# A change to a kernel

A Trainium2 kernel in raw Bass. Each change is traced through the code before it is run; then its result is given, and at the end why.

## The inputs

From the reference program:

~~~python
kernel_name = 'mk_gnn_preln_d2_gnn_r8_2c064e'
~~~

The reference program's inputs, by name, type and shape:

~~~text
x: float32 [1250, 512]
src: int32 [20000]
dst: int32 [20000]
L0_gnn_ln1_g: float32 [512]
L0_gnn_ln1_b: float32 [512]
L0_gnn_Wl: float32 [512, 512]
L0_gnn_Wr: float32 [512, 512]
L0_gnn_att: float32 [8, 64]
L0_gnn_gat_bias: float32 [512]
L0_gnn_ln2_g: float32 [512]
L0_gnn_ln2_b: float32 [512]
L0_gnn_W1: float32 [512, 2048]
L0_gnn_b1: float32 [2048]
L0_gnn_W2: float32 [2048, 512]
L0_gnn_b2: float32 [512]
L1_gnn_ln_g: float32 [3, 512]
L1_gnn_ln_b: float32 [3, 512]
L1_gnn_W: float32 [3, 512, 512]
L1_gnn_b: float32 [3, 512]
~~~

## The kernel

This version passes the check below. Parts that the changes do not touch are left out, as marked.

~~~python
from contextlib import ExitStack
import concourse.bass as bass
from concourse import mybir
ALU = mybir.AluOpType
ACT = mybir.ActivationFunctionType
AX = mybir.AxisListType
F32 = mybir.dt.float32
BF16 = mybir.dt.bfloat16
FP16 = mybir.dt.float16
I32 = mybir.dt.int32
F32R = mybir.dt.float32r
P = 128
ROUND = 1.5 * 2.0 ** 23
# ... lines 14 to 17 left out
class Count:
    def __init__(self, sem):
        self.sem, self.value = sem, 0
    def up(self, by=1):
        self.value += by
        return self.sem, by
    def now(self):
        return self.sem, self.value
def over(ap, axis, n):
    shape = list(ap.shape)
    shape.insert(axis, n)
    return ap.unsqueeze(axis).broadcast_to(shape)
# ... lines 30 to 33 left out
def build(nc, ins, out):
    N, D = ins["x"].shape
    E = ins["src"].shape[0]
    HEADS, C = ins["L0_gnn_att"].shape
    F = ins["L0_gnn_W1"].shape[1]
    LAYERS = ins["L1_gnn_W"].shape[0]
    NB = -(-N // P)
    NP = NB * P
    LAST = N - (NB - 1) * P
    KC = D // P
    FC = F // P
    EP = 125
    EJ = E // EP
    LOW = 32
    HIGH = NP // LOW
    HPB = P // LOW
    PACK = 2048
    PAIR = 2 * P
    NG = (E + NB * (PAIR - 1)) // PAIR
    NC = 2 * NG
    SG = P // HEADS
    SK = NC // SG
    RUN = SK * P
# ... lines 57 to 60 left out
    SPLITS = 2
    TW = D + HEADS
    ZRING = 2
    QUAD = 2 * PAIR
# ... lines 65 to 76 stand in the diff
        def sb(name, shape, dt=F32):
            return ctx.enter_context(nc.sbuf_tensor(name, shape, dt))
        left_table = nc.dram_tensor("left_table", (NP, TW), F32, kind="Internal").ap()
        bank = ctx.enter_context(nc.psum_tensor("bank", [P, 8, 512], F32))
# ... lines 81 to 83 left out
        iota = sb("iota", [P, max(NC, EJ)])
        minus_own = sb("minus_own", [P, 1])
        is_head = sb("is_head", [P, HEADS])
        is_run = sb("is_run", [P, SG])
# ... lines 88 to 112 left out
        SIZE = (nc.sbuf_usable_end - arena_at) // 32 * 8
        arena = sb("arena", [P, SIZE])
        class Plan:
            def __init__(self, at, end=SIZE, base=arena):
                self.at, self.end, self.base = at, end, base
            def room(self, words):
                assert self.at + words <= self.end, (self.at, words, self.end)
                self.at += words
                return self.at - words
            def take(self, *shape, dt=F32):
                size = 1
                for n in shape:
                    size *= n
                words = size if dt in (F32, I32) else -(-size // 2)
                at = self.room(words)
                ap = self.base[:, at:at + words]
                if dt is not F32:
                    ap = ap.bitcast(dt)
                if len(shape) > 1:
                    names = " ".join(f"a{i}" for i in range(len(shape)))
                    ap = ap.rearrange(f"p ({names}) -> p {names}", **{f"a{i}": n for i, n in enumerate(shape)})
                return ap
            def rounded(self, name, *shape):
                size = 1
                for n in shape:
                    size *= n
                at = self.room(size)
                t = nc.alloc_sbuf_tensor_at(name, [P, *shape], F32R, offset=arena_at + 4 * at)
                return t[(slice(None),) * (1 + len(shape))]
        W1_AT = SIZE - KC * F
# ... lines 143 to 147 left out
        earlier = plan.take(P)
        src_of = plan.take(NC, dt=I32)
        src_low = plan.take(NC)
        code = plan.take(NC)
        key = plan.take(NC)
# ... lines 153 to 158 left out
        plan = Plan(0, W1_AT - EARLY)
        xr_hi, xr_lo = plan.rounded("xr_hi", NB, D), plan.rounded("xr_lo", NB, D)
        linear = plan.rounded("linear", NB, 2, HEADS)
        after_right = plan.at
        w_left = plan.take(KC, D)
        w_right = plan.take(KC, D)
        trans = [plan.take(KC, P) for _ in range(3)]
        wa = plan.take(2, KC, HEADS)
        att_linear = plan.take(D)
        tile = [plan.take(TW) for _ in range(4)]
        scratch = plan.take(NG * (NB - 1) + NG + 4 * NC)
        ranked = Plan(W1_AT).take(HIGH * EJ)
        in_counts = lambda: Plan(0, NB * NP, counts[:, :, :].rearrange("p b n -> p (b n)"))
        sort = in_counts()
        digit = sort.take(EJ, dt=BF16)
        digits = sort.take(HIGH, EJ, dt=BF16)
# ... lines 175 to 193 stand in the diff
        rows_y = [plan.take(2, D) for _ in range(2)]
        gap_t = plan.take(QUAD)
        hot_t = [plan.rounded(f"hot_t{i}", QUAD) for i in range(2)]
        score = plan.take(NC, HEADS)
        plan = in_counts()
        key_rows = plan.take(SK, P)
# ... lines 200 to 203 left out
        ends = plan.take(4 * SG)
        small = plan.take(9 * SG)
        carry_rows = plan.take(2 * SG)
# ... lines 207 to 217 left out
        hot = [plan.take(P) for _ in range(4)]
# ... lines 219 to 255 left out
        rows3 = [plan.take(D) for _ in range(2)]
        PAD_FROM = LAST // 32 * 32
        R0 = slice(0, EP)
        H8 = slice(0, HEADS)
        edge_view = lambda ap: ap.rearrange("(p j) -> p j", j=EJ)
# ... lines 261 to 263 left out
        at = 0
        for name, n in (("L0_gnn_ln1_g", KC), ("L0_gnn_ln1_b", KC), ("L0_gnn_ln2_g", KC), ("L0_gnn_ln2_b", KC),
                        ("L1_gnn_ln_g", KC * LAYERS), ("L1_gnn_ln_b", KC * LAYERS), ("L0_gnn_b1", FC)):
            vectors[name] = at
            vector_rows.append((name, at, n))
            at += n
        assert at == VECTORS
        column = lambda name, k: columns[:, vectors[name] + k:vectors[name] + k + 1]
# ... lines 272 to 278 stand in the diff
            for _ in range(steps):
                next(program, None)
        def beside(program, steps, j):
            advance(program, (j + 1) * steps // EJ - j * steps // EJ)
# ... lines 283 to 297 left out
        d_again = [sem(f"again{i}_in") for i in range(DEPTH)]
        d_w2 = [sem(f"w2_{i}_in") for i in range(len(W2_PARTS) - 1)]
        d_x2, d_layer_w, d_layer_b, d_out = sem("x_again_in"), sem("layer_w_in"), sem("layer_b_in"), sem("rows_out")
        vo, ao, to, go = count("vector_order"), count("scalar_order"), count("tensor_order"), count("gpsimd_order")
# ... lines 302 to 309 stand in the diff
        att_split, att_weighted, att_folded = count("att_split"), count("att_weighted"), count("att_folded")
        right_hi, right_split = count("right_hi"), count("right_split")
        twice_normed, biased = count("twice_normed"), count("biased")
        x_turned, trans_ready, projected, tile_ready = count("x_turned"), count("trans_ready"), count("projected"), count("tile_ready")
        slots_ready, keys_laid, keys_turned, keys_copied = count("slots_ready"), count("keys_laid"), count("keys_turned"), count("keys_copied")
        halves_ready, z_primed, local_spread, hot_t_ready = count("halves_ready"), count("z_primed"), count("local_spread"), count("hot_t_ready")
        seeded, rows_added, rows_weighted, pair_scored = count("seeded"), count("rows_added"), count("rows_weighted"), count("pair_scored")
        sources_kept, linear_added, targets_kept = count("sources_kept"), count("linear_added"), count("targets_kept")
        scores_laid, scores_turned, ends_laid, ends_summed = count("scores_laid"), count("scores_turned"), count("ends_laid"), count("ends_summed")
        carries_laid, carries_spread, shifted_down, exp_ready = count("carries_laid"), count("carries_spread"), count("shifted_down"), count("exp_ready")
        exp_turned, agg_zero, weights_ready = count("exp_turned"), count("agg_zero"), count("weights_ready")
        message, hot_ready, tile_summed, sums_added = count("message"), count("hot_ready"), count("tile_summed"), count("sums_added")
        edge_hots, pair_counted, counts_copied, counts_apart = count("edge_hots"), count("pair_counted"), count("counts_copied"), count("counts_apart")
        in_degree, den_ready, att_added, att_added_pool = count("in_degree"), count("den_ready"), count("att_added"), count("att_added_pool")
        normed, rows_turned, rows_moved, rows_hi, rows_lo, rest_added = count("normed"), count("rows_turned"), count("rows_moved"), count("rows_hi"), count("rows_lo"), count("rest_added")
# ... lines 325 to 332 left out
        def sync(s):
            s.dma_start(src_in[R0, :], edge_view(ins["src"])).then_inc(d_edges, 16)
            s.dma_start(dst_in[R0, :], edge_view(ins["dst"])).then_inc(d_edges, 16)
            s.dma_start(x_in[:, 0:NB - 1, :], ins["x"][0:(NB - 1) * P, :].rearrange("(b p) d -> p b d", p=P)).then_inc(d_x, 16)
            s.wait_ge(padded.sem, 1)
            s.dma_start(x_in[0:LAST, NB - 1, :], ins["x"][(NB - 1) * P:N, :]).then_inc(d_x, 16)
            for name, at, n in vector_rows:
# ... lines 340 to 342 left out
                s.dma_start(columns_in[at:at + n, :], src.rearrange("(k p) -> k p", p=P)).then_inc(d_vectors, 16)
# ... lines 344 to 348 left out
            for b in range(NB):
                s.wait_ge(tile_ready.sem, 2 * b + 1)
# ... lines 351 to 357 left out
            s.wait_ge(tile_summed.sem, NC)
# ... lines 359 to 389 left out
        def gpsimd(g):
            g.memset(x_in[PAD_FROM:P, NB - 1, :], 0.0).then_inc(*padded.up())
            g.wait_ge(*padded.now())
            g.iota(digits[:, DIGITS_BY_VECTOR:LOW, :], [[1, LOW - DIGITS_BY_VECTOR], [0, EJ]], base=DIGITS_BY_VECTOR, channel_multiplier=0,
                   allow_small_or_imprecise_dtypes=True).then_inc(*digits_low.up())
# ... lines 395 to 397 left out
            g.affine_select(out=ident[:, :], in_=ident[:, :], compare_op=ALU.not_equal, fill=1.0,
                            base=0, pattern=[[-1, P]], channel_multiplier=1)
            g.affine_select(out=earlier, in_=ones[:, :], compare_op=ALU.is_ge, fill=0.0,
                            base=-1, pattern=[[1, P]], channel_multiplier=-1)
            g.iota(iota[:, :], [[1, max(NC, EJ)]], base=0, channel_multiplier=0, allow_small_or_imprecise_dtypes=True)
# ... lines 403 to 408 stand in the diff
            g.wait_ge(d_w, 32)
            g.wait_ge(att_split.sem, 1)
            for p, w in zip(products, (w_left, w_right)):
                g.tensor_tensor(p.rearrange("p (k n) -> p k n", n=D), w, over(att_linear, 1, KC), ALU.mult).then_inc(*att_weighted.up())
            g.wait_ge(d_bias, 32)
            def split_right(b):
                g.wait_ge(right_hi.sem, b + 1)
                g.tensor_tensor(xr_lo[:, b, :], tile[2 * (b % 2) + 1][:, 0:D], as_float(xr_hi[:, b, :]), ALU.subtract)
                g.tensor_tensor(linear[:, b, 1, :], tile[2 * (b % 2) + 1][:, D:TW], as_float(linear[:, b, 0, :]), ALU.subtract).then_inc(*right_split.up())
            steps_done = 0
            for b in range(NB):
                g.wait_ge(twice_normed.sem, b + 1)
                g.tensor_tensor(state[:, b, :], state[:, b, :], gat_bias, ALU.add).then_inc(*biased.up())
                if b % TWO == TWO - 1:
# ... lines 423 to 440 stand in the diff
                    g.indirect_dma_start(out=gathered[n % DEPTH][:, i, :], out_offset=None, in_=left_table,
                                         in_offset=bass.IndirectOffsetOnAxis(ap=src_of[:, c:c + 1], axis=0)).then_inc(landed[n % DEPTH], 16)
            g.wait_ge(slots_ready.sem, 1)
# ... lines 444 to 456 left out
            for b in range(GROUP, NB):
                a3 = agg[:, b, :].rearrange("p (h c) -> p h c", c=C)
                g.tensor_tensor(a3, a3, over(agg_den[:, b, 0:HEADS], 2, C), ALU.mult).then_inc(*go.up())
# ... lines 460 to 471 left out
            for b in range(NB - 1, 0, -1):
                own_columns, before = counts[:, :, b * P:(b + 1) * P], counts[:, :, (b - 1) * P:b * P]
                g.tensor_tensor(own_columns, own_columns, before, ALU.subtract).then_inc(*counts_apart.up())
# ... lines 475 to 482 left out
        def tensor(t):
            def turn(rows_ap, psum, done):
                for k in range(KC):
                    ins_ = t.transpose(bank[:, psum, k * P:(k + 1) * P], rows_ap[:, k * P:(k + 1) * P], ident[:, :])
                ins_.then_inc(*done.up())
            def projections():
# ... lines 489 to 497 left out
                for b in range(NB):
# ... lines 499 to 501 left out
                    for side, w in enumerate((w_left, w_right)):
                        t.wait_ge(trans_ready.sem, b + 1)
                        t.wait_ge(d_w, 32)
                        if b:
                            t.wait_ge(tile_ready.sem, 2 * (b - 1) + side + 1)
# ... lines 507 to 510 left out
                        t.wait_ge(att_folded.sem, 2)
                        for k in range(KC):
                            ins_ = t.matmul(bank[:, 4 + side, 0:HEADS], trans[b % 3][:, k, :], wa[:, side, k, :], start=(k == 0), stop=(k == KC - 1))
                        ins_.then_inc(*projected.up())
# ... lines 515 to 527 stand in the diff
                t.matmul(bank[R0, 6, 0:radix], ones[R0, R0], shifted[R0, 0:radix], start=True, stop=False)
                t.matmul(bank[R0, 6, 0:radix], earlier[R0, R0], per_digit[R0, 0:radix], start=False, stop=True).then_inc(*digit_starts.up())
            t.wait_ge(constants.sem, 1)
            t.wait_ge(d_vectors, 16 * len(vector_rows))
            t.transpose(bank[:, 7, 0:VECTORS], columns_in[0:VECTORS, :], ident[0:VECTORS, 0:VECTORS]).then_inc(*vectors_turned.up())
            projecting = projections()
            digit_sums(LOW)
            advance(projecting, sum(NORM_STEPS) + LOW_STEPS)
            pick(0, EP, EJ, lambda j: beside(projecting, COLUMN_STEPS, j))
            advance(projecting, HIGH_STEPS)
            digit_sums(HIGH)
            t.wait_ge(base_ready.sem, 1)
            t.wait_ge(columns_ready.sem, 1)
            t.matmul(bank[:, 7, 0:HIGH], ones[R0, :], total[R0, 0:HIGH], start=True, stop=True).then_inc(*block_sums.up())
            advance(projecting, PLACE_STEPS)
            pick(1, P, NC, lambda j: None)
            t.wait_ge(keys_laid.sem, 1)
            for k in range(SK):
                ins_ = t.transpose(flat[:, k * P:(k + 1) * P], key_rows[:, k, :], ident[:, :])
            ins_.then_inc(*keys_turned.up())
            def spread_local(m):
                if m == 0:
                    t.wait_ge(halves_ready.sem, 1)
                if m >= 2:
                    t.wait_ge(hot_t_ready.sem, m - 1)
                for q in range(QUAD // P):
                    c = QUAD // P * m + q
                    ins_ = t.matmul(bank[:, 4 + m % 2, q * P:(q + 1) * P], local_half[:, c:c + 1].broadcast_to([P, P]), ident_half, start=True, stop=True)
                ins_.then_inc(*local_spread.up())
            def add_right(n):
                at = t.value_load(block_of[0:1, n:n + 1], min_val=0, max_val=NB - 1)
                t.wait_ge(hot_t_ready.sem, n // 2 + 1)
                t.wait_ge(seeded.sem, n + 1)
                for i in range(2):
                    mine = hot_t[n // 2 % 2][:, (n % 2 * 2 + i) * P:(n % 2 * 2 + i + 1) * P]
                    for part in (xr_hi, xr_lo):
                        ins_ = t.matmul(bank[:, 2 * (n % ZRING) + i, :], mine, part[:, bass.ds(at, 1), :].rearrange("p b n -> p (b n)"),
                                        start=False, stop=(part is xr_lo), skip_group_check=True)
                ins_.then_inc(*rows_added.up())
                for i in range(2):
# ... lines 568 to 572 left out
                    ins_ = t.matmul(bank[:, 6 + c // LINEAR_TILES % 2, at_column:at_column + 2 * HEADS], mine,
                                    linear[:, bass.ds(at, 1), :, :].rearrange("p b w h -> p (b w h)"), start=True, stop=True, skip_group_check=True)
                ins_.then_inc(*linear_added.up())
# ... lines 576 to 578 left out
            t.wait_ge(tile_ready.sem, 2 * NB)
            for k in range(2 * ZRING):
                ins_ = t.matmul(bank[:, k, :], iota_node[:, 0:P], iota_node[:, 0:512], start=True, stop=True)
            ins_.then_inc(*z_primed.up())
            t.wait_ge(right_split.sem, NB)
# ... lines 584 to 588 left out
            for k in range(SK):
                ins_ = t.transpose(flat[:, k * P:(k + 1) * P], score_rows[:, k, :], ident[:, :])
            ins_.then_inc(*scores_turned.up())
            t.wait_ge(ends_laid.sem, 1)
            t.matmul(bank[H8, 6, 0:4 * SG], is_head[:, :], ends, start=True, stop=True).then_inc(*ends_summed.up())
            t.wait_ge(carries_laid.sem, 1)
            t.matmul(bank[:, 6, 128:128 + 2 * SG], to_rows[:, :], carry_rows[H8, :], start=True, stop=True).then_inc(*carries_spread.up())
            t.wait_ge(exp_ready.sem, 1)
            for k in range(SK):
                ins_ = t.transpose(flat[:, k * P:(k + 1) * P], turned[:, k * P:(k + 1) * P], ident[:, :])
            ins_.then_inc(*exp_turned.up())
            for n in range(NG):
# ... lines 601 to 607 left out
                for i in range(2):
# ... lines 609 to 613 left out
                    t.matmul(bank[:, SUMS + n % 2, 0:HEADS + 1], hot[c % 4], weights[:, c, :], start=(i == 0), stop=(i == 1)).then_inc(*tile_summed.up())
                if n:
                    t.wait_ge(counts_copied.sem, n)
                for i in range(2):
                    c = 2 * n + i
                    t.wait_ge(edge_hots.sem, c + 1)
                    for at in range(0, NP, 512):
                        end = min(NP, at + 512)
                        ins_ = t.matmul(flat[:, COUNT_AT + at:COUNT_AT + end], low_hot[c % 4], code_hot[c % 4][:, at:end],
                                        start=(c == 0), stop=(c == NC - 1), skip_group_check=True)
                    if i:
                        ins_.then_inc(*pair_counted.up())
# ... lines 626 to 646 left out
            def hidden_product(n):
# ... lines 648 to 654 left out
                for i, (a, b, k) in enumerate(terms):
                    ins_ = t.matmul(bank[:, s, 0:cols], a[:, k, :], b[:, k, 0:cols], start=(i == 0), stop=(i == len(terms) - 1))
                ins_.then_inc(*hidden_done.up())
            def output_product(n):
# ... lines 659 to 661 left out
                for q, b in enumerate(blocks_of(g0)):
                    rows = rows_in(b)
                    if f == 0 and g0:
                        t.wait_ge(output_added.sem, g0 - GROUP + q + 1)
                    for i, (a, w) in enumerate(three((hidden_hi[s], hidden_lo[s]), (w2_hi[s], w2_lo[s]))):
                        ins_ = t.matmul(bank[0:rows, 2 + q, :], a[:, q * P:q * P + rows], w, start=(f == 0 and i == 0), stop=(f == FC - 1 and i == 2))
                ins_.then_inc(*output_done.up())
# ... lines 669 to 687 left out
            def project_of(i, b):
# ... lines 689 to 694 left out
                for n, (a, w, k) in enumerate(terms):
                    ins_ = t.matmul(bank[:, 6 + s, :], a[:, k, :], w[:, k, :], start=(n == 0), stop=(n == len(terms) - 1))
                ins_.then_inc(*conv_projected.up())
# ... lines 698 to 700 left out
            def convolutions(exact):
                def aggregate(i, b, first, end):
# ... lines 703 to 708 left out
                    for s in range(first, end):
                        t.wait_ge(hw_ready.sem, i * NB + s + 1)
                        for part in (hw_hi, hw_lo):
# ... lines 712 to 714 left out
                            ins_ = t.matmul(bank[0:n, r % SUMS3, :], lhs, rhs, start=(s == 0 and part is hw_hi), stop=(s == NB - 1 and part is hw_lo))
                    if end == NB:
                        ins_.then_inc(*aggregated.up())
# ... lines 718 to 766 left out
        def scalar(a):
# ... lines 768 to 772 left out
            def move_turned(dest, psum, gain, offset):
                for k in range(KC):
                    ins_ = a.activation(dest[:, k, :], bank[:, psum, k * P:(k + 1) * P], ACT.Identity,
                                        bias=column(offset[0], offset[1] + k), scale=column(gain[0], gain[1] + k))
                return ins_
            def one_hot(out_ap, gap_ap, iota_ap, minus_ap):
                a.activation(gap_ap, iota_ap, ACT.Abs, bias=minus_ap).then_inc(*ao.up())
                a.wait_ge(*ao.now())
                return a.activation(out_ap, gap_ap, ACT.Relu, bias=ones[0:iota_ap.shape[0], 0:1], scale=-1.0)
            def projections():
# ... lines 783 to 789 left out
                for b in range(NB):
# ... lines 791 to 793 left out
                    for side in range(2):
# ... lines 795 to 800 left out
                        if b >= 2 and side == 1:
                            a.wait_ge(right_split.sem, b - 1)
                        a.activation(tile[n % 4][:, 0:D], bank[:, 2 + side, :], ACT.Copy)
                        a.activation(tile[n % 4][:, D:TW], bank[:, 4 + side, 0:HEADS], ACT.Copy).then_inc(*tile_ready.up())
                        if side:
                            a.wait_ge(*tile_ready.now())
# ... lines 807 to 821 stand in the diff
                a.activation(x_scale[:, nth, blocks], x_moments[:, nth, blocks, 1], ACT.Sqrt, bias=eps[:, :]).then_inc(*x_rooted[nth].up())
            def x_norm(nth, g):
                a.wait_ge(x_scaled[nth].sem, g + 1)
                for b in range(g * TWO, (g + 1) * TWO):
                    scale, shift = x_scale[:, nth, b:b + 1], x_shift[:, nth, b:b + 1]
                    if nth == 0:
# ... lines 828 to 833 left out
            projecting = projections()
            for t in range(NG2 + 3):
# ... lines 836 to 838 left out
                    x_norm(0, t - 1)
                if 0 <= t - 2 < NG2:
                    x_root(1, t - 2)
                if 0 <= t - 3 < NG2:
# ... lines 843 to 852 stand in the diff
                a.activation(gap_t, bank[:, 4 + m % 2, :], ACT.Abs, bias=minus_own[:, :]).then_inc(*ao.up())
                if m >= 2:
                    a.wait_ge(rows_added.sem, 2 * (m - 1))
# ... lines 856 to 859 left out
            def seed(n):
                at = 2 * (n % ZRING)
# ... lines 862 to 866 left out
                a.activation(bank[:, at:at + 2, :], gathered[n % DEPTH][:, :, 0:D], ACT.Copy).then_inc(*seeded.up())
# ... lines 868 to 882 left out
            def hot_of(c):
                if c >= 4:
                    a.wait_ge(tile_summed.sem, c - 3)
                one_hot(hot[c % 4], gap[c % 4], iota[:, 0:P], minus_local[:, c:c + 1]).then_inc(*hot_ready.up())
            def copy_counts(n):
                at = a.value_load(block_of[0:1, n:n + 1], min_val=0, max_val=NB - 1)
# ... lines 889 to 891 left out
                a.activation(counts[:, :, bass.ds(at * P, P)], flat[:, COUNT_AT:COUNT_AT + NP].rearrange("p (b n) -> p b n", n=P), ACT.Copy).then_inc(*counts_copied.up())
# ... lines 893 to 1063 left out
        def vector(v):
            def averages(rows_ap):
                k = averaged.value
                v.bn_stats(stat[:, k % SLOTS, :], rows_ap).then_inc(*vo.up())
                v.wait_ge(*vo.now())
                v.bn_aggr(moments[:, k % SLOTS, :], stat[:, k % SLOTS, :]).then_inc(*averaged.up())
                return k
            def normalise(k, out_ap, rows_ap):
                v.wait_ge(rooted.sem, k + 1)
# ... lines 1073 to 1087 stand in the diff
                s3 = by_digit(running, radix)
                v.wait_ge((digits_high if radix == HIGH else digits_low).sem, 1)
                v.wait_ge(*vo.now())
                v.tensor_tensor(by_digit(match, radix), over(digit[R0, :], 1, radix), digits[R0, 0:radix, :], ALU.is_equal).then_inc(*vo.up())
                v.wait_ge(*vo.now())
                v.tensor_tensor_scan(running[R0, 0:radix * EJ], match[R0, 0:radix * EJ], match[R0, 0:radix * EJ], 0.0, ALU.add, ALU.max).then_inc(*vo.up())
                v.memset(shifted[R0, 0:1], 0.0).then_inc(*vo.up())
                v.wait_ge(*vo.now())
                v.tensor_copy(total[R0, 0:radix], s3[:, :, EJ - 1]).then_inc(*vo.up())
                v.tensor_copy(shifted[R0, 1:radix], s3[:, 0:radix - 1, EJ - 1]).then_inc(*vo.up())
                v.wait_ge(*vo.now())
                v.tensor_tensor(per_digit[R0, 0:radix], total[R0, 0:radix], shifted[R0, 0:radix], ALU.subtract).then_inc(*digit_counts.up())
            def start_digits(radix):
                v.wait_ge(*digit_counts.now())
                v.wait_ge(digit_starts.sem, digit_counts.value)
                return v.scalar_tensor_tensor(base_of[R0, 0:radix], bank[R0, 6, 0:radix], -1.0, shifted[R0, 0:radix], ALU.add, ALU.subtract)
            def place_edges(radix, by):
                r3 = by_digit(ranked, radix)
                v.wait_ge(*vo.now())
                v.tensor_tensor(r3, by_digit(running, radix), over(base_of[R0, 0:radix], 2, EJ), ALU.add).then_inc(*vo.up())
                v.wait_ge(*vo.now())
                v.tensor_tensor(r3, r3, by_digit(match, radix), ALU.mult).then_inc(*vo.up())
                v.wait_ge(*vo.now())
                v.tensor_reduce(place[R0, :], r3.rearrange("p k j -> p j k"), AX.X, ALU.add).then_inc(*vo.up())
                if radix == HIGH:
                    v.wait_ge(constants.sem, 1)
                    v.tensor_reduce(is_head[:, :], ident[:, :].rearrange("p (g h) -> p h g", h=HEADS), AX.X, ALU.add)
                    v.tensor_reduce(is_run[:, :], ident[:, :].rearrange("p (g h) -> p g h", h=HEADS), AX.X, ALU.add)
# ... lines 1116 to 1132 stand in the diff
                        v.wait_ge(once_normed.sem, b + 1)
                    elif b == 0:
                        v.wait_ge(d_x, 32)
                    v.bn_stats(stat[:, b, :], (state if nth else x_in)[:, b, :]).then_inc(*vo.up())
                v.wait_ge(*vo.now())
                for b in range(g * TWO, (g + 1) * TWO):
                    ins_ = v.bn_aggr(x_moments[:, nth, b, :], stat[:, b, :])
                ins_.then_inc(*x_averaged[nth].up())
            def x_rows_scale(nth, g):
                blocks = slice(g * TWO, (g + 1) * TWO)
                v.wait_ge(x_rooted[nth].sem, g + 1)
                v.reciprocal(x_scale[:, nth, blocks], x_scale[:, nth, blocks]).then_inc(*vo.up())
                v.wait_ge(*vo.now())
                v.scalar_tensor_tensor(x_shift[:, nth, blocks], x_moments[:, nth, blocks, 0], -1.0, x_scale[:, nth, blocks], ALU.mult, ALU.mult).then_inc(*x_scaled[nth].up())
            def before_projections():
                v.wait_ge(d_wide, 16)
                v.tensor_scalar(att_relu, att_linear, 1.0 - SLOPE, None, ALU.mult).then_inc(*vo.up())
                v.wait_ge(*vo.now())
                v.tensor_scalar(att_linear, att_linear, SLOPE, None, ALU.mult).then_inc(*att_split.up())
# ... lines 1152 to 1164 left out
            def pad_blocks():
                v.wait_ge(block_sums.sem, 1)
                v.tensor_copy(block_end, bank[:, 7, 0:HIGH].rearrange("p (b q) -> p b q", q=HPB)[:, :, HPB - 1]).then_inc(*vo.up())
                v.memset(block_before[:, 0:1], 0.0).then_inc(*vo.up())
                v.wait_ge(*vo.now())
                v.tensor_copy(block_before[:, 1:NB], block_end[:, 0:NB - 1]).then_inc(*vo.up())
                v.wait_ge(*vo.now())
                v.tensor_tensor(block_n, block_end, block_before, ALU.subtract).then_inc(*vo.up())
# ... lines 1173 to 1179 stand in the diff
                v.tensor_tensor(pair_at, pair_end, pairs, ALU.subtract).then_inc(*vo.up())
                v.wait_ge(*vo.now())
                v.scalar_tensor_tensor(shift, pair_at, float(PAIR), block_before, ALU.mult, ALU.subtract).then_inc(*vo.up())
                v.wait_ge(*vo.now())
                b3 = base_of[R0, 0:HIGH].rearrange("p (b q) -> p b q", q=HPB)
                v.tensor_tensor(b3, b3, over(shift[R0, :], 2, HPB), ALU.add).then_inc(*vo.up())
                p3 = passed.rearrange("p (g b) -> p g b", b=NB - 1)
                v.tensor_tensor(p3, over(pair_at[:, 1:NB], 1, NG), over(iota[:, 0:NG], 2, NB - 1), ALU.is_le).then_inc(*vo.up())
                v.wait_ge(*vo.now())
                v.tensor_reduce(block_f, p3, AX.X, ALU.add).then_inc(*vo.up())
                v.wait_ge(*vo.now())
                v.tensor_copy(block_of[:, :], block_f[0:1, :]).then_inc(*vo.up())
# ... lines 1192 to 1231 stand in the diff
            v.scalar_tensor_tensor(local[:, :].rearrange("p (g i) -> p g i", i=2), over(block_f, 2, 2), -float(P),
                                   key[:, :].rearrange("p (g i) -> p g i", i=2), ALU.mult, ALU.add).then_inc(*vo.up())
            v.wait_ge(*vo.now())
            v.tensor_scalar(local[:, :], local[:, :], -1.0, None, ALU.add).then_inc(*vo.up())
            v.wait_ge(*vo.now())
            v.tensor_copy(local_half, local[:, :]).then_inc(*halves_ready.up())
            v.tensor_scalar(minus_local, local, -1.0, None, ALU.mult).then_inc(*vo.up())
            v.scalar_tensor_tensor(code[:, :], code[:, :], float(P), local[:, :], ALU.mult, ALU.add).then_inc(*slots_ready.up())
            v.wait_ge(*slots_ready.now())
            v.tensor_copy(key_rows.rearrange("p k (g h) -> p k g h", h=HEADS), over(key.rearrange("p (g k) -> p k g", k=SK), 3, HEADS)).then_inc(*keys_laid.up())
# ... lines 1242 to 1247 left out
            v.tensor_scalar(reset[:, 1:RUN], reset[:, 1:RUN], FAR, None, ALU.mult).then_inc(*vo.up())
            first_of_run, last_of_run = turned_key[:, 0:1], turned_key[:, RUN - 1:RUN]
            v.tensor_scalar(not_first, turned_key, first_of_run, FAR, ALU.not_equal, ALU.mult).then_inc(*vo.up())
            v.tensor_scalar(not_last, turned_key, last_of_run, FAR, ALU.not_equal, ALU.mult).then_inc(*vo.up())
# ... lines 1252 to 1257 left out
            for n in range(NG):
                at, y = 2 * (n % ZRING), rows_y[n % 2]
                sc = score[:, 2 * n:2 * n + 2, :].rearrange("p i h -> p (i h)")
                v.wait_ge(rows_added.sem, n + 1)
                v.scalar_tensor_tensor(y, bank[:, at:at + 2, :], 0.0, over(att_relu, 1, 2), ALU.max, ALU.mult).then_inc(*rows_weighted.up())
# ... lines 1263 to 1269 left out
            v.wait_ge(targets_kept.sem, -(-NC // LINEAR_TILES))
# ... lines 1271 to 1274 left out
            v.tensor_copy(score_rows.rearrange("p k (g h) -> p k g h", h=HEADS), score.rearrange("p (g k) h -> p k g h", k=SK)).then_inc(*scores_laid.up())
# ... lines 1276 to 1288 left out
            v.tensor_copy(small[H8, 0:4 * SG], bank[H8, 6, 0:4 * SG]).then_inc(*vo.up())
            v.memset(small[H8, 4 * SG:7 * SG], 0.0).then_inc(*vo.up())
            v.memset(carry_rows[H8, :], FAR).then_inc(*vo.up())
            v.wait_ge(*vo.now())
            for dest, one, other in ((wall[:, 1:SG], last_key[:, 1:SG], last_key[:, 0:SG - 1]),
# ... lines 1294 to 1297 left out
                v.tensor_scalar(dest, dest, FAR, None, ALU.mult).then_inc(*vo.up())
# ... lines 1299 to 1302 left out
            v.tensor_tensor(carry_f[:, 1:SG], chain_f[:, 0:SG - 1], over_f[:, 1:SG], ALU.add).then_inc(*vo.up())
            v.tensor_tensor(carry_b[:, 0:SG - 1], chain_b[:, 1:SG], over_f[:, 1:SG], ALU.add).then_inc(*carries_laid.up())
            c3 = ends[:, 0:2 * SG].rearrange("p (w g) -> p w g", w=2)
            v.wait_ge(carries_spread.sem, 1)
            v.tensor_tensor(c3, bank[:, 6, 128:128 + 2 * SG].rearrange("p (w g) -> p w g", w=2), over(is_run[:, :], 1, 2), ALU.mult).then_inc(*vo.up())
# ... lines 1308 to 1315 left out
            v.tensor_tensor(turned, turned, ahead_max, ALU.subtract).then_inc(*shifted_down.up())
# ... lines 1317 to 1320 left out
            v.tensor_copy(weights[:, :, 0:HEADS].rearrange("p (g k) h -> p k g h", k=SK),
                          flat[:, 0:RUN].rearrange("p (k g h) -> p k g h", g=SG, h=HEADS)).then_inc(*weights_ready.up())
            v.wait_ge(*weights_ready.now())
            def add_sums(n):
                s0 = n % SUMS
                at = block_number(n)
# ... lines 1327 to 1335 left out
            for n in range(NG):
# ... lines 1337 to 1340 left out
                v.tensor_tensor(w.rearrange("p i (h c) -> p i h c", c=C), gathered[s][:, :, 0:D].rearrange("p i (h c) -> p i h c", c=C),
                                over(weights[:, 2 * n:2 * n + 2, 0:HEADS], 3, C), ALU.mult).then_inc(*message.up())
                for c in (2 * n, 2 * n + 1):
# ... lines 1344 to 1346 left out
                    v.tensor_scalar(code_hot[c % 4], iota_node, code[:, c:c + 1], None, ALU.is_equal).then_inc(*edge_hots.up())
# ... lines 1348 to 1357 left out
            def add_attention(b):
                a3 = agg[:, b, :].rearrange("p (h c) -> p h c", c=C)
                v.tensor_tensor(a3, a3, over(agg_den[:, b, 0:HEADS], 2, C), ALU.mult).then_inc(*vo.up())
# ... lines 1361 to 1393 left out
            def degree_steps():
# ... lines 1395 to 1398 left out
                for b in range(NB):
                    ins_ = v.tensor_reduce(most[:, b:b + 1], counts[:, b, :], AX.X, ALU.max)
# ... lines 1401 to 1430 left out
            def add_output(g0):
                for q, b in enumerate(blocks_of(g0)):
                    rows = rows_in(b)
# ... lines 1434 to 1503 left out
            first = []
# ... lines 1505 to 1589 left out
~~~

## The check

Each version is built for the chip and then run in the instruction-level simulator with its race detector on. The run must end, and the outputs must be finite and agree with the reference within bounds. A version can fail by a data race, a semaphore race, a deadlock, NaN or inf, wrong values, a read of memory that it has not written, or a refusal by the build. The simulator fills memory that was never written with NaN and refuses most reads of bytes that still belong to an earlier tile.

## Change 1, to the kernel above

~~~diff
--- before.py
+++ after.py
@@ -65,12 +65,13 @@
     LINEAR_TILES = 512 // (2 * HEADS)
     COUNT_AT = 5 * 512
     W1_PARTS = 2 * KC
-    RING = 8
+    BATCH, QUARTET = 16, 4
+    BATCHES = EJ // BATCH
     VECTORS = KC * (4 + 2 * LAYERS) + FC
     TWO = 2
     NG2 = NB // TWO
     DIGITS_BY_VECTOR = LOW // 2
-    assert NB == 10 and E == EP * EJ and N < PACK and SG * SK == NC and NP % LOW == 0
+    assert NB == 10 and E == EP * EJ and EJ % BATCH == 0 and N <= 2048 and N < PACK and SG * SK == NC and NP % LOW == 0
     with ExitStack() as ctx:
         sem = lambda n: ctx.enter_context(nc.semaphore(n))
         count = lambda n: Count(sem(n))
@@ -175,19 +176,20 @@
         match = sort.take(HIGH * EJ, dt=BF16)
         running = sort.take(HIGH * EJ, dt=BF16)
         src_in, dst_in, digit_i = sort.take(EJ, dt=I32), sort.take(EJ, dt=I32), sort.take(EJ, dt=I32)
-        src_g, dst_g, packed, place, place_hi, place_lo, minus_row = [sort.take(EJ) for _ in range(7)]
+        place, quotient = sort.take(EJ), sort.take(EJ)
+        place_hi, place_lo, src_half, dst_half = [sort.take(EJ, dt=FP16) for _ in range(4)]
+        iota_four = sort.take(max(NC, EJ), QUARTET, dt=FP16)
         total, shifted, per_digit, base_of = [sort.take(HIGH) for _ in range(4)]
         block_end, block_before, block_n, pairs, pair_end, pair_at, shift = [sort.take(NB) for _ in range(7)]
         columns_in = sort.take(P)
         x_moments, x_scale, x_shift = sort.take(2, NB, 2), sort.take(2, NB), sort.take(2, NB)
-        rings = Plan(0, HIGH * EJ, ranked)
-        pick_row = [rings.take(P) for _ in range(RING)]
-        pick_col = [rings.take(max(NC, EJ)) for _ in range(RING)]
-        pick_gap = [rings.take(P) for _ in range(RING)]
+        rings = Plan(W1_AT)
+        pick_dst, pick_src = [[rings.take(BATCH // QUARTET, P, QUARTET, dt=FP16) for _ in range(n)] for n in (3, 2)]
+        pick_col = [rings.take(BATCH // QUARTET, max(NC, EJ), QUARTET, dt=FP16) for _ in range(2)]
         products = [ranked[:, side * KC * D:(side + 1) * KC * D] for side in range(2)]
         late = Plan(0, NG * (NB - 1) + NG + 4 * NC, scratch)
         passed, block_f = late.take(NG * (NB - 1)), late.take(NG)
-        slots_i, part_i, high_i, low_i = [late.take(NC, dt=I32) for _ in range(4)]
+        high_i, low_i = [late.take(NC, dt=I32) for _ in range(2)]
         plan = Plan(after_right, W1_AT - EARLY)
         gathered = [plan.take(2, TW) for _ in range(DEPTH)]
         agg_at = plan.at
@@ -272,7 +274,7 @@
         rows_in = lambda b: min(P, N - b * P)
         STEPS = NB + NB * 2 * KC
         NORM_STEPS = [2, 4, 6, 6, 6]
-        LOW_STEPS, COLUMN_STEPS, HIGH_STEPS = 20, 6, 12
+        LOW_STEPS, COLUMN_STEPS, HIGH_STEPS = 20, 10, 12
         PLACE_STEPS = STEPS - sum(NORM_STEPS) - LOW_STEPS - COLUMN_STEPS - HIGH_STEPS
         SPLIT_FIRST = (sum(NORM_STEPS) + LOW_STEPS - 1) // (2 * KC + 1)
         def advance(program, steps):
@@ -302,8 +304,7 @@
         padded, constants, digits_low, digits_high = count("pad_zero"), count("constants"), count("digits_low"), count("digits_high")
         vectors_turned, columns_ready = count("vectors_turned"), count("columns_ready")
         digit_counts, digit_starts, base_ready, block_sums = count("digit_counts"), count("digit_starts"), count("base_ready"), count("block_sums")
-        placed, negated = count("placed"), count("negated")
-        hot_by_scalar, hot_by_pool, hot_columns, picked = count("hot_by_scalar"), count("hot_by_pool"), count("hot_columns"), count("picked")
+        hot_once, hot_columns, hot_src, batch_hot, picked = count("hot_once"), count("hot_columns"), count("hot_src"), count("batch_hot"), count("picked")
         x_averaged, x_rooted, x_scaled = ([count(f"{name}_{nth}") for nth in ("first", "second")] for name in ("x_averaged", "x_rooted", "x_scaled"))
         once_normed = count("once_normed")
         averaged, rooted = count("averaged"), count("rooted")
@@ -403,6 +404,7 @@
             g.memset(eps[:, :], LN_EPS)
             g.memset(zero[:, :], 0.0)
             g.iota(minus_own[:, :], [[0, 1]], base=0, channel_multiplier=-1, allow_small_or_imprecise_dtypes=True)
+            g.iota(iota_four, [[1, max(NC, EJ)], [0, QUARTET]], base=0, channel_multiplier=0, allow_small_or_imprecise_dtypes=True)
             g.iota(iota_node, [[1, NP]], base=0, channel_multiplier=0, allow_small_or_imprecise_dtypes=True).then_inc(*constants.up())
             g.iota(digits[:, LOW:HIGH, :], [[1, HIGH - LOW], [0, EJ]], base=LOW, channel_multiplier=0,
                    allow_small_or_imprecise_dtypes=True).then_inc(*digits_high.up())
@@ -423,18 +425,8 @@
                     steps_done += NORM_STEPS[b // TWO]
                 while right_split.value < (steps_done - 1) // (2 * KC + 1):
                     split_right(right_split.value)
-            def hot_rows(nth, out_rows, row):
-                g.wait_ge(placed.sem, nth + 1)
-                for j in range(1, EJ, 3):
-                    if j >= RING:
-                        g.wait_ge(picked.sem, nth * EJ + j - RING + 1)
-                    g.tensor_scalar(pick_row[j % RING][R0, 0:out_rows], iota[R0, 0:out_rows], row[R0, j:j + 1], None, ALU.is_equal).then_inc(*hot_by_pool.up())
-            while right_split.value < SPLIT_FIRST:
-                split_right(right_split.value)
-            hot_rows(0, EP, place_hi)
             while right_split.value < NB:
                 split_right(right_split.value)
-            hot_rows(1, P, place_lo)
             def gather(landed, n):
                 for i in range(2):
                     c = 2 * n + i
@@ -515,13 +507,14 @@
                         yield
             def pick(nth, out_rows, width, between):
                 for j in range(EJ):
-                    i = j % RING
-                    if j % 3 == 0:
-                        t.wait_ge(hot_by_scalar.sem, nth * ((EJ + 2) // 3) + j // 3 + 1)
-                    if j % 3 == 1:
-                        t.wait_ge(hot_by_pool.sem, nth * ((EJ + 1) // 3) + j // 3 + 1)
-                    t.wait_ge(hot_columns.sem, nth * EJ + j + 1)
-                    t.matmul(bank[0:out_rows, 6, 0:width], pick_row[i][R0, 0:out_rows], pick_col[i][R0, 0:width], start=(j == 0), stop=(j == EJ - 1)).then_inc(*picked.up())
+                    n, at = nth * BATCHES + j // BATCH, (j % BATCH // QUARTET, j % QUARTET)
+                    if j % BATCH == 0:
+                        t.wait_ge(batch_hot.sem, n + 1)
+                    for psum, rows in ((6, pick_dst[n % 3]), (7, pick_src[n % 2])):
+                        ins_ = t.matmul(bank[0:out_rows, psum, 0:width], rows[R0, at[0], 0:out_rows, at[1]], pick_col[n % 2][R0, at[0], 0:width, at[1]],
+                                        start=(j == 0), stop=(j == EJ - 1))
+                    if j % BATCH == BATCH - 1:
+                        ins_.then_inc(*picked.up())
                     between(j)
             def digit_sums(radix):
                 t.wait_ge(digit_counts.sem, 1 + (radix == HIGH))
@@ -807,15 +800,6 @@
                             a.activation(xr_hi[:, b, :], tile[n % 4][:, 0:D], ACT.Copy)
                             a.activation(linear[:, b, 0, :], tile[n % 4][:, D:TW], ACT.Copy).then_inc(*right_hi.up())
                         yield
-            def hot_rows(nth, out_rows, row, between):
-                for j in range(EJ):
-                    if j % 3 == 0:
-                        i = j % RING
-                        a.wait_ge(negated.sem, nth + 1)
-                        if j >= RING:
-                            a.wait_ge(picked.sem, nth * EJ + j - RING + 1)
-                        one_hot(pick_row[i][R0, 0:out_rows], pick_gap[i][R0, 0:out_rows], iota[R0, 0:out_rows], minus_row[R0, j:j + 1]).then_inc(*hot_by_scalar.up())
-                    between(j)
             def x_root(nth, g):
                 blocks = slice(g * TWO, (g + 1) * TWO)
                 a.wait_ge(x_averaged[nth].sem, g + 1)
@@ -843,10 +827,6 @@
                     x_norm(1, t - 3)
                     advance(projecting, NORM_STEPS[t - 3])
             advance(projecting, LOW_STEPS)
-            hot_rows(0, EP, place_hi, lambda j: beside(projecting, COLUMN_STEPS, j))
-            advance(projecting, HIGH_STEPS)
-            advance(projecting, PLACE_STEPS)
-            hot_rows(1, P, place_lo, lambda j: None)
             advance(projecting, STEPS)
             def target_hots(m):
                 a.wait_ge(local_spread.sem, m + 1)
@@ -1073,15 +1053,10 @@
                 v.reciprocal(rstd[:, k % SLOTS, :], deviation[:, k % SLOTS, :]).then_inc(*vo.up())
                 v.wait_ge(*vo.now())
                 return v.tensor_scalar(out_ap, rows_ap, moments[:, k % SLOTS, 0:1], rstd[:, k % SLOTS, :], ALU.subtract, ALU.mult)
-            def divide(quotient, value, by, remainder):
-                v.tensor_scalar(quotient, value, 1.0 / by, -(by - 1) / 2.0 / by, ALU.mult, ALU.add).then_inc(*vo.up())
-                v.wait_ge(*vo.now())
-                ins_ = v.tensor_scalar(quotient, quotient, ROUND, ROUND, ALU.add, ALU.subtract)
-                if remainder is None:
-                    return ins_
-                ins_.then_inc(*vo.up())
-                v.wait_ge(*vo.now())
-                return v.scalar_tensor_tensor(remainder, quotient, -float(by), value, ALU.mult, ALU.add)
+            def divide(result, raw, value, by):
+                v.tensor_scalar(raw, value, 1.0 / by, -(by - 1) / 2.0 / by, ALU.mult, ALU.add).then_inc(*vo.up())
+                v.wait_ge(*vo.now())
+                return v.tensor_scalar(result, raw, ROUND, ROUND, ALU.add, ALU.subtract)
             def by_digit(ap, radix):
                 return ap[R0, 0:radix * EJ].rearrange("p (k j) -> p k j", j=EJ)
             def count_digits(radix):
@@ -1116,17 +1091,30 @@
                     v.tensor_copy(ident_half, ident[:, :]).then_inc(*vo.up())
                     v.tensor_copy(to_rows[:, :].rearrange("q (g h) -> q g h", h=HEADS), over(ident[0:HEADS, 0:HEADS], 1, SG))
                 v.wait_ge(*vo.now())
-                divide(place_hi[R0, :], place[R0, :], by, place_lo[R0, :]).then_inc(*placed.up())
-            def hot_cols(nth, out_rows, width, row, col):
-                v.wait_ge(*placed.now())
-                v.tensor_scalar(minus_row[R0, :], row[R0, :], -1.0, None, ALU.mult).then_inc(*negated.up())
-                for j in range(EJ):
-                    i = j % RING
-                    if j >= RING:
-                        v.wait_ge(picked.sem, nth * EJ + j - RING + 1)
-                    if j % 3 == 2:
-                        v.tensor_scalar(pick_row[i][R0, 0:out_rows], iota[R0, 0:out_rows], row[R0, j:j + 1], None, ALU.is_equal)
-                    v.tensor_scalar(pick_col[i][R0, 0:width], iota[R0, 0:width], col[R0, j:j + 1], packed[R0, j:j + 1], ALU.is_equal, ALU.mult).then_inc(*hot_columns.up())
+                divide(place_hi[R0, :], quotient[R0, :], place[R0, :], by).then_inc(*vo.up())
+                v.wait_ge(*vo.now())
+                v.scalar_tensor_tensor(place_lo[R0, :], place_hi[R0, :], -float(by), place[R0, :], ALU.mult, ALU.add).then_inc(*vo.up())
+            def hot_batches(nth, out_rows, width, row, col):
+                by_four = lambda ap, n, m: over(ap[R0, n % BATCHES * BATCH:(n % BATCHES + 1) * BATCH].rearrange("p (g q) -> p g q", q=QUARTET), 2, m)
+                numbers = lambda m: over(iota_four[R0, 0:m, :], 1, BATCH // QUARTET)
+                v.wait_ge(*vo.now())
+                v.wait_ge(constants.sem, 1)
+                first, end = nth * BATCHES, (nth + 1) * BATCHES
+                for n in range(first, end + 1):
+                    if n < end:
+                        if n >= 3:
+                            v.wait_ge(picked.sem, n - 2)
+                        v.tensor_tensor(pick_dst[n % 3][R0, :, 0:out_rows, :], numbers(out_rows), by_four(row, n, out_rows), ALU.is_equal).then_inc(*hot_once.up())
+                    if n > first:
+                        hot = pick_dst[(n - 1) % 3][R0, :, 0:out_rows, :]
+                        v.wait_ge(hot_src.sem, n)
+                        v.tensor_tensor(hot, hot, by_four(dst_half, n - 1, out_rows), ALU.mult).then_inc(*batch_hot.up())
+                    if n < end:
+                        if n >= 2:
+                            v.wait_ge(picked.sem, n - 1)
+                        v.tensor_tensor(pick_col[n % 2][R0, :, 0:width, :], numbers(width), by_four(col, n, width), ALU.is_equal).then_inc(*hot_columns.up())
+                        v.wait_ge(hot_once.sem, n + 1)
+                        v.tensor_tensor(pick_src[n % 2][R0, :, 0:out_rows, :], pick_dst[n % 3][R0, :, 0:out_rows, :], by_four(src_half, n, out_rows), ALU.mult).then_inc(*hot_src.up())
             def x_average(nth, g):
                 for b in range(g * TWO, (g + 1) * TWO):
                     if nth:
@@ -1173,7 +1161,7 @@
                 v.wait_ge(*vo.now())
                 v.tensor_scalar(block_n, block_n, 1.0, float(PAIR - 1), ALU.max, ALU.add).then_inc(*vo.up())
                 v.wait_ge(*vo.now())
-                divide(pairs, block_n, PAIR, None).then_inc(*vo.up())
+                divide(pairs, pairs, block_n, PAIR).then_inc(*vo.up())
                 v.wait_ge(*vo.now())
                 v.tensor_tensor_scan(pair_end, pairs, pairs, 0.0, ALU.add, ALU.max).then_inc(*vo.up())
                 v.wait_ge(*vo.now())
@@ -1192,40 +1180,35 @@
             for k in range(DIGITS_BY_VECTOR):
                 v.memset(digits[:, k, :], float(k)).then_inc(*vo.up())
             v.wait_ge(d_edges, 32)
-            v.tensor_copy(src_g[R0, :], src_in[R0, :]).then_inc(*vo.up())
-            v.tensor_copy(dst_g[R0, :], dst_in[R0, :]).then_inc(*vo.up())
             v.tensor_scalar(digit_i[R0, :], dst_in[R0, :], LOW - 1, None, ALU.bitwise_and).then_inc(*vo.up())
-            v.wait_ge(*vo.now())
-            v.scalar_tensor_tensor(packed[R0, :], dst_g[R0, :], float(PACK), src_g[R0, :], ALU.mult, ALU.add).then_inc(*vo.up())
+            v.tensor_copy(src_half[R0, :], src_in[R0, :]).then_inc(*vo.up())
+            v.tensor_copy(dst_half[R0, :], dst_in[R0, :]).then_inc(*vo.up())
+            v.wait_ge(*vo.now())
             v.tensor_copy(digit[R0, :], digit_i[R0, :]).then_inc(*vo.up())
             count_digits(LOW)
             before_projections()
             start_digits(LOW).then_inc(*vo.up())
             place_edges(LOW, EJ)
-            hot_cols(0, EP, EJ, place_hi, place_lo)
-            v.wait_ge(picked.sem, EJ)
-            v.tensor_copy(packed[R0, :], bank[R0, 6, 0:EJ]).then_inc(*vo.up())
-            v.wait_ge(*vo.now())
-            v.tensor_copy(digit_i[R0, :], packed[R0, :]).then_inc(*vo.up())
-            v.wait_ge(*vo.now())
-            v.tensor_scalar(digit_i[R0, :], digit_i[R0, :], (PACK * LOW).bit_length() - 1, None, ALU.arith_shift_right).then_inc(*vo.up())
+            hot_batches(0, EP, EJ, place_hi, place_lo)
+            v.wait_ge(picked.sem, BATCHES)
+            v.tensor_copy(digit_i[R0, :], bank[R0, 6, 0:EJ]).then_inc(*vo.up())
+            v.tensor_scalar(dst_half[R0, :], bank[R0, 6, 0:EJ], 1.0, None, ALU.add).then_inc(*vo.up())
+            v.wait_ge(*vo.now())
+            v.tensor_scalar(digit_i[R0, :], digit_i[R0, :], LOW.bit_length() - 1, None, ALU.arith_shift_right).then_inc(*vo.up())
+            v.tensor_copy(src_half[R0, :], bank[R0, 7, 0:EJ]).then_inc(*vo.up())
             v.wait_ge(*vo.now())
             v.tensor_copy(digit[R0, :], digit_i[R0, :]).then_inc(*vo.up())
-            v.tensor_scalar(packed[R0, :], packed[R0, :], float(PACK), None, ALU.add).then_inc(*vo.up())
             count_digits(HIGH)
             start_digits(HIGH).then_inc(*base_ready.up())
             pad_blocks()
             place_edges(HIGH, P)
-            hot_cols(1, P, NC, place_lo, place_hi)
-            v.wait_ge(picked.sem, 2 * EJ)
-            v.tensor_copy(slots_i, bank[:, 6, 0:NC]).then_inc(*vo.up())
-            v.wait_ge(*vo.now())
-            v.tensor_scalar(src_of[:, :], slots_i, PACK - 1, None, ALU.bitwise_and).then_inc(*vo.up())
-            v.tensor_scalar(part_i, slots_i, PACK.bit_length() - 1, None, ALU.arith_shift_right).then_inc(*vo.up())
+            hot_batches(1, P, NC, place_lo, place_hi)
+            v.wait_ge(picked.sem, 2 * BATCHES)
+            v.tensor_copy(src_of[:, :], bank[:, 7, 0:NC]).then_inc(*vo.up())
+            v.tensor_copy(key[:, :], bank[:, 6, 0:NC]).then_inc(*vo.up())
             v.wait_ge(*vo.now())
             v.tensor_scalar(high_i, src_of[:, :], P.bit_length() - 1, None, ALU.arith_shift_right).then_inc(*vo.up())
             v.tensor_scalar(low_i, src_of[:, :], P - 1, None, ALU.bitwise_and).then_inc(*vo.up())
-            v.tensor_copy(key[:, :], part_i).then_inc(*vo.up())
             v.wait_ge(*vo.now())
             v.tensor_copy(src_low[:, :], low_i).then_inc(*vo.up())
             v.tensor_copy(code[:, :], high_i).then_inc(*vo.up())
~~~

### Trace

**Step 1. Hunks in order.**
- Constants: `RING` goes, `BATCH, QUARTET = 16, 4` and `BATCHES = EJ // BATCH` come, with wider asserts.
- Arena: seven fp32 rows in `sort` become `place`, `quotient`, four fp16 rows and `iota_four`. `rings` becomes `Plan(W1_AT)` with fp16 `pick_dst` x3, `pick_src` x2, `pick_col` x2. `late` loses `slots_i` and `part_i`.
- `COLUMN_STEPS` goes from 6 to 10.
- Counters: `placed, negated, hot_by_*` leave; `hot_once, hot_src, batch_hot` arrive; `picked` now counts batches.
- gpsimd: one more iota; `hot_rows` removed.
- tensor: `pick` accumulates into banks 6 and 7.
- scalar: `hot_rows` removed.
- vector: new `divide`, new `hot_batches`, and a main sequence that no longer unpacks.

**Step 2. Space.** `sort` loses 7·EJ words and gains 2·EJ + 4·EJ/2 + 2·max(NC, EJ). That is 4·EJ + 2·max(NC, EJ). It shrinks whenever max(NC, EJ) < 1.5·EJ. With EJ = 160, NG = 22550 // 256 = 88 and NC = 176, the change is 992 against 1120. The rings are 3·1024 + 2·1024 words plus 2·8·max(NC, EJ) = 2816 here, 7936 in all, against KC·F words. With F = 2048 from L0_gnn_W1's shape and KC = 4 that is 8192 words, so they fit; `room` asserts on it.

**Step 3. Region of the rings.** The rings still start where `ranked` starts, but are no longer bounded by HIGH·EJ. Does `place_edges(HIGH, P)` write `ranked` while TensorE still reads rings? The vector stream has passed `v.wait_ge(picked.sem, BATCHES)`, which the last matmul of pass 0 raises. In each pass the reduce out of `ranked` is followed by `vo` waits before the first `pick_dst` write. `products` is consumed in the attention fold, before `place_edges(LOW, EJ)`. The W1 loads that reuse this area are left out; their wait cannot be checked for the words past `ranked`.

**Step 4. Loop of `hot_batches`, pass 0.**
- n=0: `pick_dst[0]` (hot_once 1), `pick_col[0]` (hot_columns 1), wait hot_once 1, `pick_src[0]` (hot_src 1).
- n=1: `pick_dst[1]`, then wait hot_src ≥ 1, in-place multiply of `pick_dst[0]` (batch_hot 1), then `pick_col[1]` and `pick_src[1]`.
- n=2: `pick_dst[2]`, batch_hot 2, then wait picked ≥ 1 before `pick_col[0]`.
- n=3: wait picked ≥ 1, `pick_dst[0]`; batch_hot 3; wait picked ≥ 2; `pick_col[1]`.
- n=BATCHES: only the last batch_hot.

The in-place multiply cannot overtake the `pick_src` product that reads the same hot rows, since hot_src is waited first. Slot n%3 is free when batch n-3 is picked, i.e. picked ≥ n-2; slot n%2 when picked ≥ n-1. Both match the printed waits.

**Step 5. Can it hang?** At trip n the strictest wait is picked ≥ n-1, meaning batch n-2, which needs batch_hot ≥ n-1. Trip n-1 issued that. In pass 1 `first` is BATCHES; hot_src and hot_once continue at BATCHES, and trip BATCHES waits picked ≥ BATCHES-1, already met. TensorE waits `n + 1` with n = nth·BATCHES + j // BATCH, and raises picked once per 16 columns. Between columns, `beside` runs projections that depend on scalar and gpsimd. Scalar now waits on no pick, and gpsimd goes straight to `while right_split.value < NB`. No cycle appears. PLACE_STEPS absorbs the extra four steps.

**Step 6. Does batch_hot cover `pick_col`?** TensorE never waits on hot_columns. For batch n, `pick_col[n % 2]` is issued before `pick_src[n % 2]`, and batch_hot n+1 follows a wait on hot_src ≥ n+1. The Trainium skill's VectorE page says a next op does not start until the pipe empties, and its overview of queues calls this engine strict FIFO; so hot_src reached means the column write has finished.

**Step 7. Bank 7, the riskiest new use.** Bank 7 first holds the transposed `columns_in`, and `t.wait_ge(columns_ready.sem, 1)` stands after pick 0, before `block_sums`. Pick 0 now writes bank 7 ahead of that wait. Could it overwrite or collide with the columns copy? Before pick 0, TensorE runs `advance(projecting, sum(NORM_STEPS) + LOW_STEPS)`, 44 steps, containing `t.wait_ge(trans_ready.sem, b + 1)`. What raises trans_ready is left out, but `move_turned` reads `column(...)` as bias and scale, so a correct passing version has the columns in SBUF by then. Also, if the copy is on vector among the left-out lines of `before_projections`, it precedes batch_hot in that queue. The copy's own line is left out, so a small doubt stays.

**Step 8. Other uses of banks 6 and 7.** `digit_sums(HIGH)` rewrites bank 6 after digit_counts ≥ 2, which vector raises after both bank 6 reads and `vo` waits. The bank 7 read into `src_half` also precedes count_digits through `v.wait_ge(*vo.now())`, so `block_sums`, behind base_ready, is later. `pad_blocks` reads bank 7 before batch_hot BATCHES+1, which pick 1 needs. The two interleaved accumulation groups lie in different banks, so neither `start` clears the other's bits. After pick 1, TensorE waits keys_laid, after both final copies.

**Step 9. Shapes and legality.** `numbers` is [p,4,m,4] and `by_four` is [p,4,m,4]; three free dims, which fits the three 3-D patterns the Trainium skill gives for `tensor_tensor`. Element (g, q) of batch n is column 16n+4g+q, and `pick` reads `(j % BATCH // QUARTET, j % QUARTET)`: the same. Both matmul operands are fp16 with step 4, on partitions 0 to 124 only, which is what was written. Output widths stay ≤ 512.

**Step 10. Values.** fp16 is exact for integers to 2048. src ≤ N-1, and dst+1 ≤ N ≤ 2048; slot numbers are below NC or 128. `place` stays fp32, and place_lo = place - by·place_hi is exact. Each output cell receives at most one edge, so PSUM is exact. Empty slots give src 0 and key 0, as the packed zero did. `dst_half` plus 1 replaces adding PACK; digit_i shifts plain dst by 5, which gives the same digit as before. Pass 1 uses row `place_lo`, column `place_hi`, width NC.

**Step 11. First writes.** `iota_four` is written before `iota_node`, whose completion raises constants; each Q7 core runs in order, so all cores finishing the later one have finished the earlier. `hot_batches` waits constants. `src_half`, `dst_half` and `place_*` come from vector under `vo` waits. In `divide(pairs, pairs, ...)` a `vo` wait parts the two writes. `src_of` and `key` are copied, then waited, before `high_i`, `low_i` and later uses.

**Step 12. Weighing.** No printed line breaks. The riskiest access is bank 7 in pick 0, closed by the trans_ready wait within the 44 earlier steps. Next come the ring words beyond `ranked`, whose W1 wait is unseen. A pass is forecast, with a data race the likeliest alternative.

Verdict before the run: it passes the check (chance of passing: 79 in 100).

### Result

The version failed with a data race.

~~~text
PsumBankConflict: PSUM bank conflict (core 0): PE WRITE(bank) and the earlier Activation READ(bank) both use PSUM bank 2, partitions 0-31, and nothing orders them: the earlier instruction is Activation instruction #126 and engine PE is only synchronized with Activation instructions through #123.
Prior Instruction I-5615 : ACT Activation wait:S[tile1_out]>=64 out=[dt.float32@arena_set+17648:[[33792, 128], [1, 512]]] in=[dt.float32@bank_set+1024:[[4096, 128], [1, 512]], 0, 1, 0] func=ActivationFunctionType.Copy 
Current Instruction I-10677 :  PE Matmult out=[dt.float32@bank_set+1024:[[4096, 128], [1, 128]]] in=[dt.float32@ident_set:[[128, 128], [1, 128]], dt.float32@counts_set+1024:[[12800, 128], [1, 128]]] start_tensor_calc=True stop_tensor_calc=True is_transpose=True tile_size=(128, 128) tile_position=(0, 0) 
~~~

## Trying a fix

Instruction #126 is the scalar copy of bank 2 into `tile` for block 9, side 0. The PE write is the `key_rows` transpose at k = 8: SK = 176 / 16 = 11, and both offsets are 1024. Before it, PE's last printed `tile_ready` wait is 2 * 8 + 1 + 1 = 18, block 8, likely #123; `2 * NB` is waited only after the transposes. Formerly pick 1 waited on `hot_by_scalar` and `hot_by_pool`, raised behind all projections and splits; the change deleted both waits. PE needs that order again. `right_split` at NB, waited before pick 1, implies `right_hi` at NB and hence every tile copy. It also orders the Pool reads of `tile` before writes that follow pick 1 into the overlapping plan from `after_right`.

~~~diff
--- before.py
+++ after.py
@@ -534,4 +534,5 @@
             t.matmul(bank[:, 7, 0:HIGH], ones[R0, :], total[R0, 0:HIGH], start=True, stop=True).then_inc(*block_sums.up())
             advance(projecting, PLACE_STEPS)
+            t.wait_ge(right_split.sem, NB)
             pick(1, P, NC, lambda j: None)
             t.wait_ge(keys_laid.sem, 1)
~~~

All projection matmuls are issued before this wait, and neither the scalar projections nor the Pool splits wait on pick 1, so no cycle should form. Every later PE write, and what scalar and vector do after pick 1, then follows the last reads of banks 2 to 5 and of `tile`. The old kernel had this order through the deleted waits. The left-out W1 loads over the longer rings remain the chief risk of a second fault. Chance of passing: 86 in 100.

The patched version passed the check.

The run confirms that the new order closes the reported race; the patched version was not run on a chip. The patch cures the fault but orders more than needed: pick 1 can no longer overlap the last copies and Pool splits. A wait for `tile_ready` at `2 * NB`, just before the key transposes, would meet the reported read. Which writes the Pool order protects rests partly on left-out lines. The try says too much of `tile`: `right_split` reaches scalar's copies and the Pool's reads, but not the last two DMAs that carry left tiles out (blocks 8 and 9), on semaphores such as the `tile1_out` in the message. Neither this wait nor the deleted ones order those DMAs' last reads, and the lines that do are left out.

## Why change 1 failed

The rule comes from the Trainium skill's PSUM page: two engines may not access one bank and quadrant at the same time, so something must order them. Before the change, scalar issued `hot_rows(1, ...)` behind its last projection copies, so pick 1's waits reached them through scalar's queue. On a chip, an overlap would raise `PSUM_COLLISION` or corrupt the left tile of block 9, by the PSUM page; whether timing brings one about is not run.

The trace in hindsight. Step 8 went wrong. It closed the transposes with "After pick 1, TensorE waits keys_laid, after both final copies", which looks only at vector's reads of banks 6 and 7. Scalar's reads of banks 2 to 5 were never checked against the write to `flat`.

Step 5 noted "Scalar now waits on no pick" as relief from deadlock, and never asked what TensorE lost with `hot_by_scalar`.

Step 6 rests on a pipe flush that the VectorE page calls no data-visibility fence, and that page says a next op that is not held starts earlier. The in-order queue is the better argument there, and the patched version passed the check. Step 2's EJ = 160 follows from the printed `EJ = E // EP` and the shape of `src`. The message's offsets alone give k = 8. Step 7's doubt about bank 7 did not show in the patched version's run. Step 12's "No printed line breaks" falls with step 8.

To carry over. When a change removes a producer engine's loop and its semaphore, list what that semaphore also ordered through the producer's queue, above all its earlier PSUM reads, and find for each later write to those banks another wait that reaches the last read.
